# A change to a kernel

A Trainium2 kernel in Tile for eight cores. Each change is traced through the code before it is run; then its result is given, and at the end why.

## The inputs

From the reference program:

~~~python
kernel_name = 'mk_adj_resnorm_d2_adj_r2_7dd7e8'
~~~

The reference program's inputs, by name, type and shape, before any split over the cores:

~~~text
x: bfloat16 [64, 128, 128]
adj: bfloat16 [64, 128, 128]
nodemask: bfloat16 [64, 128]
L0_gnn_W1: bfloat16 [5, 128, 256]
L0_gnn_b1: bfloat16 [5, 256]
L0_gnn_W2: bfloat16 [5, 256, 128]
L0_gnn_b2: bfloat16 [5, 128]
L0_gnn_fusion_w: bfloat16 [5]
L1_gnn_weight: bfloat16 [5, 128, 128]
L1_gnn_w_ih: bfloat16 [384, 128]
L1_gnn_w_hh: bfloat16 [384, 128]
L1_gnn_b_ih: bfloat16 [384]
L1_gnn_b_hh: bfloat16 [384]
~~~

## The kernel

This version passes the check below.

~~~python
import ml_dtypes
import numpy as np
from concourse import bass, mybir
AF = mybir.ActivationFunctionType
ALU = mybir.AluOpType
BF = mybir.dt.bfloat16
F32 = mybir.dt.float32
GROUPS = [
    list(range(25)),
    [0, 1, 2, 3, 4, 5, 6, 7, 8],
    [0, 9, 10, 11, 12, 13, 14],
    [6, 7, 8, 12, 13, 14],
    [3, 4, 5, 9, 10, 11],
]
NG = [32, 9, 7, 6, 6]
EO = [0, 32, 41, 48, 54]
NE = 60
CO = [0, 256, 328, 384, 432]
NC = 480
AO = [0, 72, 128, 176]
NB, D, N, L = 8, 128, 128, 5
EPS = 1e-5
CB = 2
NCH = NB // CB
CW = CB * N
PERIOD = 5680.0
STEP = dict(tp=0, hn=331, agg=754, Wn=886, Wr=1017, ag=1086, Wz=1148, Cr=1567, Cn=1698, Cz=1829, r=2014, z=2370,
            rh=2837, zc=2906, zh=3269, id=3383, n=4146, t1=4733, hN=5141)
def input_shard_spec():
    all8 = ("core_a", "core_b", "hbm")
    return {"x": (all8, None, None), "adj": (all8, None, None), "nodemask": (all8, None)}
def _constants():
    sel = np.zeros((32, NE), np.float32)
    mem = np.zeros((32, NE), np.float32)
    for g, idx in enumerate(GROUPS):
        for k, i in enumerate(idx):
            sel[i, EO[g] + k] = 1
            mem[idx, EO[g] + k] = 1
    c32 = np.concatenate([sel, np.tile(np.eye(32), (1, 4))], 1)
    ca = np.zeros((128, 316), np.float32)
    ca[:, 0:128] = np.eye(128)
    ca[:, 128:188] = np.tile(mem, (4, 1))
    ca[:, 188:316] = np.kron(np.eye(4), np.ones((32, 32)))
    blk = np.kron(np.eye(4, dtype=np.float32), np.ones((32, NE), np.float32))
    ind = np.zeros((5, 504), np.float32)
    for g in range(5):
        ind[g, CO[g] : CO[g] + 8 * NG[g]] = 1
    rs = np.zeros((128, 4, 2, 72), np.float32)
    sc = np.zeros((128, 4, 2, 128), np.float32)
    for g in range(1, 5):
        n = NG[g]
        for h in range(2):
            for q in range(4):
                for k, i in enumerate(GROUPS[g]):
                    row = (4 * h + q) * n + k
                    rs[32 * q + i, g - 1, h, row] = 1
                    sc[row, g - 1, h, 32 * q + i] = 1
    to = lambda a: np.ascontiguousarray(a).astype(ml_dtypes.bfloat16)
    return to(c32), to(ca), to(blk), to(ind), to(rs.reshape(128, -1)), to(sc.reshape(128, -1)[0:72])
class _Bank:
    def __init__(self, name, dtype, reserve=0):
        self.name, self.dtype, self.reserve = name, dtype, reserve
        self.users, self.left, self.bank, self.tile = [], 0, None, None
    def __getitem__(self, key):
        return self.tile[key]
class _Plan:
    LAT = {"PE": 200, "ACT": 155, "DVE": 150, "POOL": 180, "SP": 0}
    def __init__(self, pool):
        self.pool, self.ops, self.last_w, self.readers, self.avail = pool, [], {}, {}, {}
    def op(self, eng, dur, reads, writes, fn, bias=0.0, target=None, tt=False):
        i = len(self.ops)
        deps = set()
        for k in reads:
            deps.update(self.last_w.get(k, ()))
        for k in writes:
            deps.update(self.last_w.get(k, ()))
            deps.update(self.readers.get(k, ()))
        t0 = max([self.avail.get(k, 0.0) for k in reads if not isinstance(k, _Bank)] + [0.0])
        self.ops.append(dict(w=writes, eng=eng, dur=dur, deps=deps, fn=fn, t0=t0, bias=bias, target=target, tt=tt,
                             banks={k for k in list(reads) + list(writes) if isinstance(k, _Bank)}))
        for k in writes:
            if self.readers.get(k):
                self.last_w[k], self.readers[k] = [i], []
            else:
                self.last_w.setdefault(k, []).append(i)
        for k in reads:
            self.readers.setdefault(k, []).append(i)
        for k in self.ops[i]["banks"]:
            k.users.append(i)
            k.left += 1
    def _lat(self, a, b):
        if (a, b) in self.order:
            return 0
        ea, eb = self.ops[a]["eng"], self.ops[b]["eng"]
        x = 80 * self.ops[b]["tt"] + 60 * (self.ops[a]["tt"] and ea != eb)
        if ea == eb:
            return {"PE": 0, "SP": 0}.get(ea, 130) + x
        return self.LAT[ea] + x
    def run(self, nbanks=8):
        ops = self.ops
        n = len(ops)
        self.order = set()
        for eng in ("PE", "ACT", "DVE", "POOL"):
            seq = sorted((i for i in range(n) if ops[i]["eng"] == eng and ops[i]["target"] is not None),
                         key=lambda j: ops[j]["target"])
            for a, b in zip(seq, seq[1:]):
                if a not in ops[b]["deps"]:
                    ops[b]["deps"].add(a)
                    self.order.add((a, b))
        succ = [[] for _ in range(n)]
        for i, o in enumerate(ops):
            for d in o["deps"]:
                succ[d].append(i)
        bl = [0.0] * n
        left = [len(x) for x in succ]
        stack = [i for i in range(n) if not left[i]]
        topo = []
        while stack:
            i = stack.pop()
            topo.append(i)
            for d in ops[i]["deps"]:
                left[d] -= 1
                if not left[d]:
                    stack.append(d)
        for i in topo:
            bl[i] = ops[i]["dur"] + max([bl[s] + self._lat(i, s) for s in succ[i]] + [0.0])
        prio = [bl[i] + ops[i]["bias"] for i in range(n)]
        end, start = [None] * n, [None] * n
        ndep = [len(o["deps"]) for o in ops]
        ready = {i: ops[i]["t0"] for i in range(n) if ndep[i] == 0}
        free = {}
        banks = {b: 0.0 for b in range(nbanks)}
        done = 0
        while done < n:
            best = None
            for eng in {ops[i]["eng"] for i in ready}:
                cand = []
                for i, r in ready.items():
                    o = ops[i]
                    if o["eng"] != eng:
                        continue
                    est = max(r, free.get(eng, 0.0))
                    new = [b for b in o["banks"] if b.bank is None]
                    if new:
                        if len(banks) < len(new) + max(b.reserve for b in new):
                            continue
                        est = max(est, sorted(banks.values())[len(new) - 1])
                    cand.append((est, i))
                if not cand:
                    continue
                m = min(c[0] for c in cand)
                i = max((c[1] for c in cand if c[0] <= m + 15), key=lambda j: prio[j])
                est = next(c[0] for c in cand if c[1] == i)
                if best is None or est < best[0]:
                    best = (est, i)
            assert best is not None, "no bank"
            est, i = best
            o = ops[i]
            for b in o["banks"]:
                if b.bank is None:
                    k = min(banks, key=lambda j: banks[j])
                    del banks[k]
                    b.bank = k
            start[i], end[i] = est, est + o["dur"]
            free[o["eng"]] = end[i]
            del ready[i]
            done += 1
            for b in o["banks"]:
                b.left -= 1
                if b.left == 0:
                    banks[b.bank] = max(end[u] + self.LAT[ops[u]["eng"]] for u in b.users)
            for s in succ[i]:
                ndep[s] -= 1
                if ndep[s] == 0:
                    ready[s] = max([ops[s]["t0"]] + [end[d] + self._lat(d, s) for d in ops[s]["deps"]])
        self.end, self.start, self.end_ = max(end), start, end
        for i in sorted(range(n), key=lambda j: (start[j], j)):
            for b in ops[i]["banks"]:
                if b.tile is None:
                    b.tile = self.pool.tile([128, 512 if b.dtype == F32 else 1024], b.dtype, name=b.name,
                                            tag=f"bank{b.bank}", bufs=1)
            ops[i]["fn"]()
def kernel(tc, ins, outs):
    nc = tc.nc
    V, S, T, G = nc.vector, nc.scalar, nc.tensor, nc.gpsimd
    out = outs[0]
    consts = _constants()
    c32_d, ca_d, blk_d, ind_d, rs_d, sc_d = [
        nc.inline_tensor(a, name=n) for a, n in zip(consts, ("k_32", "k_a", "k_blk", "k_ind", "k_rs", "k_sc"))
    ]
    x_d, adj_d = ins["x"], ins["adj"]
    from contextlib import ExitStack
    with ExitStack() as st:
        cp = st.enter_context(tc.sbuf_pool(name="const", bufs=1))
        pp = st.enter_context(tc.psum_pool(name="ps", bufs=1))
        plan = _Plan(pp)
        op = plan.op
        cnt = [0]
        def sb(shape, dtype=BF, name="t"):
            cnt[0] += 1
            return cp.tile(shape, dtype, name=f"{name}_{cnt[0]}")
        def psf(name, reserve=0):
            cnt[0] += 1
            return _Bank(f"{name}_{cnt[0]}", F32, reserve)
        def psb(name, reserve=0):
            cnt[0] += 1
            return _Bank(f"{name}_{cnt[0]}", BF, reserve)
        S.preload_act_table_set("natural_log_exp_and_others")
        adj32 = sb([32, NB, 32], name="adj32")
        c32 = sb([32, 188], name="c32")
        ca = sb([128, 316], name="ca")
        blk = sb([128, 240], name="blk")
        ind = sb([5, 504], name="ind")
        rs_t = sb([128, 4, 2, 72], name="rs")
        sc_t = sb([72, 4, 2, 128], name="sc")
        x_sb = sb([128, NB, D], name="x_sb")
        xq = sb([128, 2, D], name="xq")
        adj_sb = sb([128, NB, N], name="adj_sb")
        W1 = sb([128, 5, 256], name="W1")
        W2 = sb([128, 5, 2, D], name="W2")
        b1 = sb([5, 256], name="b1")
        b2 = sb([5, D], name="b2")
        fw = sb([128, 5], name="fw")
        wl = sb([128, L, D], name="wl")
        wih = sb([128, 3, D], name="wih")
        whh = sb([128, 3, D], name="whh")
        brow = sb([6, D], name="brow")
        maskb = sb([128, NB, N], name="maskb")
        sy, sa, sg = nc.sync, nc.scalar, nc.gpsimd
        sy.dma_start(out=adj32[:], in_=adj_d[:, 0:32, 0:32].rearrange("b i j -> i b j"))
        sa.dma_start(out=c32[:], in_=c32_d[:])
        sy.dma_start(out=ca[:], in_=ca_d[:])
        sa.dma_start(out=blk[:], in_=blk_d[:])
        xv = x_d[:, 0:32, :].rearrange("(h q) n d -> q n h d", h=2)
        for q in range(4):
            sy.dma_start(out=xq[32 * q : 32 * q + 32, :, :], in_=xv[q])
        sa.dma_start(out=W1[:], in_=ins["L0_gnn_W1"][:].rearrange("g d h -> d g h"))
        sg.dma_start(out=b1[:], in_=ins["L0_gnn_b1"][:])
        sg.dma_start(out=ind[:], in_=ind_d[:])
        sg.dma_start(out=fw[:], in_=ins["L0_gnn_fusion_w"][:].unsqueeze(0).broadcast_to([128, 5]))
        sg.dma_start(out=b2[:], in_=ins["L0_gnn_b2"][:])
        sy.dma_start(out=W2[:], in_=ins["L0_gnn_W2"][:].rearrange("g (p k) d -> p g k d", k=2))
        sy.dma_start(out=rs_t[:], in_=rs_d[:].rearrange("p (g h m) -> p g h m", g=4, h=2))
        sy.dma_start(out=sc_t[:], in_=sc_d[:].rearrange("p (g h m) -> p g h m", g=4, h=2))
        sy.dma_start(out=x_sb[:], in_=x_d[:].rearrange("b n d -> n b d"))
        sy.dma_start(out=whh[:], in_=ins["L1_gnn_w_hh"][:].rearrange("(p k) d -> p k d", k=3))
        sy.dma_start(out=wih[:], in_=ins["L1_gnn_w_ih"][:].rearrange("(p k) d -> p k d", k=3))
        sy.dma_start(out=wl[:], in_=ins["L1_gnn_weight"][:].rearrange("l d e -> (l d) e").rearrange("(p k) e -> p k e", k=5))
        sy.dma_start(out=adj_sb[:], in_=adj_d[:].rearrange("b n d -> n b d"))
        sg.dma_start(out=brow[0:3, :], in_=ins["L1_gnn_b_ih"][:].rearrange("(k p) -> k p", k=3))
        sg.dma_start(out=brow[3:6, :], in_=ins["L1_gnn_b_hh"][:].rearrange("(k p) -> k p", k=3))
        sy.dma_start(
            out=maskb[:].rearrange("p b n -> p (b n)"),
            in_=ins["nodemask"][:].rearrange("b n -> (b n)").unsqueeze(0).broadcast_to([128, NB * N]),
        )
        plan.avail.update(
            adj32=3000, c32=3400, ca=3300, blk=3900, xq=5300, W1=5500, b1=4500, ind=5500, fw=6500, b2=7000,
            W2=6900, rs=7400, sc=7900, x_sb=8700, whh=9100, wih=9500, wl=10100, adj_sb=10900, brow=9000,
            maskb=12000,
        )
        ident, memq, bdones = ca[:, 0:128], ca[:, 128:188], ca[:, 188:316]
        sel, eye4 = c32[:, 0:60], c32[:, 60:188]
        rs, sc = rs_t[:], sc_t[:]
        one32 = sb([32, 2 * NE], name="one32")
        eps_t = sb([128, 1], F32, name="eps_t")
        tiny_t = sb([128, 1], F32, name="tiny_t")
        nhalf = sb([128, 2], F32, name="nhalf")
        Hs = sb([128, 2, 512], name="Hs")
        at2 = sb([72, 256], name="at2")
        V.memset(one32[:], 1.0)
        V.memset(tiny_t[:], 1e-18)
        V.memset(eps_t[:], EPS)
        G.memset(nhalf[:], -0.5)
        G.memset(Hs[:, :, NC:512], 0.0)
        G.memset(at2[:, 224:256], 0.0)
        pe_rate = [0.833]
        pe = lambda cols: pe_rate[0] * cols
        act = lambda cols, nap=0, sbuf=False: (92 if sbuf else 50) + 0.833 * cols + 93 * nap
        dvp = lambda cols, nap=0: 65 + 1.04 * cols + 65 * nap
        dvb = lambda cols: 68 + 0.52 * cols
        dv4 = lambda cols, nap=0: 70 + 0.26 * cols + 65 * nap
        gp = psf("gp")
        def f():
            gv = gp[:, 0 : 2 * NE].rearrange("p (h e) -> p h e", h=2)
            T.matmul(gv, eye4, sel.unsqueeze(1).broadcast_to([32, 2, NE]), start=True, stop=False, skip_group_check=True)
            for b in range(NB):
                q, h = b % 4, b // 4
                T.matmul(gv[32 * q : 32 * q + 32, h, :], adj32[:, b, :], sel, start=False, stop=True,
                         skip_group_check=True, tile_position=(0, 32 * q))
        op("PE", pe(600), ["adj32", "c32"], [gp], f)
        adT_p = psb("adT_p")
        def f():
            for b in range(NB):
                T.transpose(adT_p[0:32, 32 * b : 32 * b + 32], adj32[:, b, :], ident[0:32, 0:32])
        op("PE", pe(8 * 32), ["adj32", "ca"], [adT_p], f)
        adT = sb([32, NB, 32], name="adT")
        op("ACT", act(256), [adT_p], ["adT"], lambda: S.copy(adT[:].rearrange("p b i -> p (b i)"), adT_p[0:32, 0:256]))
        P = sb([128, 2, NE], name="P")
        op("DVE", dvp(120), [gp, "ca"], ["P"],
           lambda: V.tensor_tensor(P[:], gp[:, 0 : 2 * NE].rearrange("p (h e) -> p h e", h=2),
                                   memq.unsqueeze(1).broadcast_to([128, 2, NE]), ALU.mult))
        dbp = psf("dbp")
        op("PE", pe(120), ["P", "ca"], [dbp],
           lambda: T.matmul(dbp[:, 0 : 2 * NE], bdones, P[:].rearrange("p h e -> p (h e)"), start=True, stop=True))
        dpp = psf("dpp")
        op("PE", pe(120), ["c32"], [dpp],
           lambda: T.matmul(dpp[:, 0 : 2 * NE], eye4, one32[:], start=True, stop=False, skip_group_check=True))
        def f():
            dpv = dpp[:, 0 : 2 * NE].rearrange("p (h e) -> p h e", h=2)
            for b in range(NB):
                q, h = b % 4, b // 4
                T.matmul(dpv[32 * q : 32 * q + 32, h, :], adT[:, b, :], memq[0:32, :], start=False, stop=True,
                         skip_group_check=True, tile_position=(0, 32 * q))
        op("PE", pe(480), ["adT", "ca"], [dpp], f)
        l1 = sb([128, 2 * NE], F32, name="l1")
        l2 = sb([128, 2 * NE], F32, name="l2")
        op("ACT", act(120, 1), [dpp], ["l2"], lambda: S.activation(l2[:], dpp[:, 0 : 2 * NE], AF.Ln, bias=tiny_t[:]))
        op("ACT", act(120, 1), [dbp], ["l1"], lambda: S.activation(l1[:], dbp[:, 0 : 2 * NE], AF.Ln, bias=tiny_t[:]))
        P2 = sb([128, 2 * NE], name="P2")
        P3 = sb([128, 2, NE], name="P3")
        op("DVE", dvp(120), ["P", dpp], ["P2"],
           lambda: V.scalar_tensor_tensor(P2[:], dpp[:, 0 : 2 * NE], 0.0, P[:].rearrange("p h e -> p (h e)"),
                                          ALU.not_equal, ALU.mult))
        op("DVE", dvp(120), ["P2", dbp], ["P3"],
           lambda: V.scalar_tensor_tensor(P3[:].rearrange("p h e -> p (h e)"), dbp[:, 0 : 2 * NE], 0.0, P2[:],
                                          ALU.not_equal, ALU.mult))
        pe4 = sb([128, 2, 4, NE], name="pe4")
        blkv = blk[:].rearrange("p (q e) -> p q e", q=4)
        lt = sb([128, 2 * NE], F32, name="lt")
        op("DVE", dvp(120), ["l1", "l2"], ["lt"], lambda: V.tensor_tensor(lt[:], l1[:], l2[:], ALU.add))
        op("DVE", dvb(480), ["P3", "blk"], ["pe4"],
           lambda: V.tensor_tensor(pe4[:], P3[:].unsqueeze(2).broadcast_to([128, 2, 4, NE]),
                                   blkv.unsqueeze(1).broadcast_to([128, 2, 4, NE]), ALU.mult))
        rr = sb([128, 2, NE], name="rr")
        op("ACT", act(120, 0, True), ["lt"], ["rr"],
           lambda: S.activation(rr[:].rearrange("p h e -> p (h e)"), lt[:], AF.Exp, scale=-0.5))
        E = sb([128, 2, 4, NE], name="E")
        op("DVE", dvb(480), ["pe4", "rr"], ["E"],
           lambda: V.tensor_tensor(E[:], pe4[:], rr[:].unsqueeze(2).broadcast_to([128, 2, 4, NE]), ALU.mult))
        up = psf("up")
        us = sb([128, NB, NE], name="us")
        def f():
            for h in range(2):
                T.matmul(up[:, 240 * h : 240 * h + 240], xq[:, h, :], E[:, h].rearrange("p q e -> p (q e)"),
                         start=True, stop=True)
        op("PE", pe(480), ["xq", "E"], [up], f)
        op("DVE", dvp(240), [up], ["us0"],
           lambda: V.tensor_copy(us[:, 0:4].rearrange("p b e -> p (b e)"), up[:, 0:240]))
        op("ACT", act(240), [up], ["us1"],
           lambda: S.copy(us[:, 4:8].rearrange("p b e -> p (b e)"), up[:, 240:480]))
        hp = [psf("hp0"), psf("hp1")]
        for k in range(2):
            op("PE", pe(NC), ["b1", "ind"], [hp[k]],
               lambda k=k: T.matmul(hp[k][:, 0:NC], b1[:, k::2], ind[:, 0:NC], start=True, stop=False,
                                    skip_group_check=True))
            def f(k=k):
                for g in range(5):
                    n = NG[g]
                    T.matmul(hp[k][:, CO[g] : CO[g] + 8 * n], W1[:, g, k::2],
                             us[:, :, EO[g] : EO[g] + n], start=False, stop=True, skip_group_check=True)
            op("PE", pe(NC), ["W1", "us0", "us1"], [hp[k]], f)
        op("ACT", act(NC), [hp[0]], ["Hs0"], lambda: S.activation(Hs[:, 0, 0:NC], hp[0][:, 0:NC], AF.Relu))
        op("DVE", dvp(NC), [hp[1]], ["Hs1"],
           lambda: V.tensor_scalar(Hs[:, 1, 0:NC], hp[1][:, 0:NC], 0.0, None, ALU.max))
        mx = sb([128, 1], F32, name="mx")
        nmx = sb([128, 1], F32, name="nmx")
        ew = sb([128, 5], F32, name="ew")
        sw = sb([128, 1], F32, name="sw")
        rw = sb([128, 1], F32, name="rw")
        nw = sb([128, 5], F32, name="nw")
        W2n = sb([128, 5, 2, D], name="W2n")
        dg = sb([5, 5], F32, name="dg")
        nwc = sb([5, 1], F32, name="nwc")
        b2n = sb([5, D], name="b2n")
        AX = mybir.AxisListType.X
        op("DVE", 75, ["fw"], ["mx"], lambda: V.reduce_max(mx[:], fw[:], axis=AX))
        op("DVE", 75, ["mx"], ["nmx"], lambda: V.tensor_scalar(nmx[:], mx[:], -1.0, None, ALU.mult))
        op("ACT", 200, ["fw", "nmx"], ["ew"], lambda: S.activation(ew[:], fw[:], AF.Exp, bias=nmx[:]))
        op("DVE", 75, ["ew"], ["sw"], lambda: V.reduce_sum(sw[:], ew[:], axis=AX))
        op("DVE", 75, ["sw"], ["rw"], lambda: V.reciprocal(rw[:], sw[:]))
        op("DVE", 135, ["ew", "rw"], ["nw"], lambda: V.tensor_scalar(nw[:], ew[:], rw[:], None, ALU.mult))
        for g in range(5):
            op("DVE", dv4(256, 1), ["W2", "nw"], ["W2n"],
               lambda g=g: V.tensor_scalar(W2n[:, g], W2[:, g], nw[:, g : g + 1], None, ALU.mult))
        op("DVE", 75, ["nw", "ca"], ["dg"], lambda: V.tensor_tensor(dg[:], nw[0:5, :], ident[0:5, 0:5], ALU.mult))
        op("DVE", 75, ["dg"], ["nwc"], lambda: V.reduce_sum(nwc[:], dg[:], axis=AX))
        op("DVE", dv4(128, 1), ["nwc", "b2"], ["b2n"], lambda: V.tensor_scalar(b2n[:], b2[:], nwc[:], None, ALU.mult))
        E0 = sb([128, 2, 4, 32], name="E0")
        op("POOL", 350, ["E"], ["E0"], lambda: G.tensor_copy(E0[:], E[:, :, :, 0:32]))
        ap_ = psf("ap_")
        def f():
            for g in range(1, 5):
                n = NG[g]
                for h in range(2):
                    o = AO[g - 1] + 4 * n * h
                    T.matmul(ap_[0:72, o : o + 4 * n], rs[:, g - 1, h, :], E[:, h, :, EO[g] : EO[g] + n],
                             start=True, stop=True)
        op("PE", pe(8 * 36), ["rs", "E"], [ap_], f)
        op("ACT", act(224), [ap_], ["at2"], lambda: S.copy(at2[:, 0:224], ap_[0:72, 0:224]))
        sp0, sp1 = psf("sp0"), psf("sp1")
        for k in range(2):
            def f(k=k):
                for c in range(2):
                    T.matmul(sp0[:, 128 * c : 128 * c + 128], Hs[:, k, 128 * c : 128 * c + 128], W2n[:, 0, k, :],
                             start=(k == 0 and c == 0), stop=(k == 1), skip_group_check=True)
            op("PE", pe(256), ["W2n", f"Hs{k}"], [sp0], f)
        for k in range(2):
            def f(k=k):
                for g in range(1, 5):
                    T.matmul(sp1[0:72, 128 * (g - 1) : 128 * g], Hs[:, k, CO[g] : CO[g] + 72], W2n[:, g, k, :],
                             start=(k == 0 and g == 1), stop=(k == 1), skip_group_check=True)
            op("PE", pe(512), ["W2n", f"Hs{k}"], [sp1], f)
        s0 = sb([128, 2, D], name="s0")
        s1 = sb([72, 4, D], name="s1")
        op("DVE", dvp(256), [sp0], ["s0"], lambda: V.tensor_copy(s0[:].rearrange("p c d -> p (c d)"), sp0[:, 0:256]))
        op("ACT", act(512), [sp1], ["s1"], lambda: S.copy(s1[:].rearrange("p c d -> p (c d)"), sp1[0:72, :]))
        rp0, rp1 = psf("rp0"), psf("rp1")
        def f():
            for c in range(2):
                T.matmul(rp0[:, 128 * c : 128 * c + 128], ind[:, 128 * c : 128 * c + 128], b2n[:],
                         start=(c == 0), stop=False, skip_group_check=True)
        op("PE", pe(256), ["ind", "b2n"], [rp0], f)
        def f():
            for g in range(1, 5):
                T.matmul(rp1[0:72, 128 * (g - 1) : 128 * g], ind[:, CO[g] : CO[g] + 72], b2n[:],
                         start=(g == 1), stop=False, skip_group_check=True)
        op("PE", pe(512), ["ind", "b2n"], [rp1], f)
        def f():
            for c in range(2):
                T.matmul(rp0[:, 128 * c : 128 * c + 128], E0[:, c].rearrange("p q i -> p (q i)"), s0[:, c, :],
                         start=False, stop=True, skip_group_check=True)
        op("PE", pe(256), ["E0", "s0"], [rp0], f)
        def f():
            for g in range(1, 5):
                T.matmul(rp1[0:72, 128 * (g - 1) : 128 * g], at2[:, AO[g - 1] : AO[g - 1] + 72], s1[:, g - 1, :],
                         start=False, stop=True, skip_group_check=True)
        op("PE", pe(512), ["at2", "s1"], [rp1], f)
        r0 = sb([128, 2, D], name="r0")
        r1 = sb([72, 4, D], name="r1")
        op("DVE", dvp(256), [rp0], ["r0"],
           lambda: V.tensor_scalar(r0[:].rearrange("p c d -> p (c d)"), rp0[:, 0:256], 0.0, None, ALU.max))
        op("ACT", act(512), [rp1], ["r1"],
           lambda: S.activation(r1[:].rearrange("p c d -> p (c d)"), rp1[0:72, :], AF.Relu))
        hT0 = sb([128, NB, N], name="hT0")
        bs = sb([128, 2, 6], F32, name="bs")
        mv = sb([128, 2, 2], F32, name="mv")
        lv = sb([128, 2], F32, name="lv")
        rv = sb([128, 2], F32, name="rv")
        x1q = sb([128, 2, D], name="x1q")
        for h in range(2):
            fp = psf("fp")
            fo = lambda fp=fp: fp[:, 0:128]
            op("PE", pe(128), ["ca", "xq"], [fp],
               lambda fo=fo, h=h: T.matmul(fo(), ident, xq[:, h, :], start=True, stop=False, skip_group_check=True))
            op("PE", pe(128), ["ca", "r0"], [fp],
               lambda fo=fo, h=h: T.matmul(fo(), ident, r0[:, h, :], start=False, stop=False, skip_group_check=True))
            def f(fo=fo, h=h):
                for g in range(1, 5):
                    T.matmul(fo(), sc[:, g - 1, h, :], r1[:, g - 1, :], start=False, stop=(g == 4),
                             skip_group_check=True)
            op("PE", pe(512), ["sc", "r1"], [fp], f)
            op("DVE", 200, [fp], [f"bs{h}"], lambda fo=fo, h=h: V.bn_stats(bs[:, h, :], fo()))
            op("DVE", 75, [f"bs{h}"], [f"mv{h}"], lambda h=h: V.bn_aggr(mv[:, h, :], bs[:, h, :]))
            op("DVE", 70, [f"mv{h}"], [f"lv{h}"],
               lambda h=h: V.tensor_scalar(lv[:, h : h + 1], mv[:, h, 1:2], EPS, None, ALU.add))
            op("POOL", 500, [f"lv{h}"], [f"rv{h}"],
               lambda h=h: G.tensor_tensor(rv[:, h : h + 1], lv[:, h : h + 1], nhalf[:, 0:1], ALU.pow))
            op("DVE", dvp(128, 2), [fp, f"mv{h}", f"rv{h}"], [f"x1q{h}"],
               lambda fo=fo, h=h: V.tensor_scalar(x1q[:, h, :], fo(), mv[:, h, 0:1], rv[:, h : h + 1],
                                                  ALU.subtract, ALU.mult))
            x1tp = psb("x1tp")
            op("PE", pe(128), [f"x1q{h}", "ca"], [x1tp],
               lambda x1tp=x1tp, h=h: T.transpose(x1tp[:, 0:128], x1q[:, h, :], ident))
            op("DVE", 65 + 0.52 * 100, [x1tp], [("hT", -1, 2 * h), ("hT", -1, 2 * h + 1)],
               lambda x1tp=x1tp, h=h: V.tensor_copy(
                   hT0[:, 4 * h : 4 * h + 4, 0:25],
                   x1tp[:, 0:128].rearrange("p (b n) -> p b n", b=4)[:, :, 0:25]))
        bsx = sb([128, NB, 6], F32, name="bsx")
        mvx = sb([128, NB, 2], F32, name="mvx")
        lvx = sb([128, NB], F32, name="lvx")
        rvx = sb([128, NB], F32, name="rvx")
        xn = sb([128, NB, D], name="xn")
        for b in range(NB):
            op("DVE", 200, ["x_sb"], [f"bsx{b}"], lambda b=b: V.bn_stats(bsx[:, b, :], x_sb[:, b, :]))
            op("DVE", 75, [f"bsx{b}"], ["mvx"], lambda b=b: V.bn_aggr(mvx[:, b, :], bsx[:, b, :]))
        op("ACT", 190, ["mvx"], ["lvx"], lambda: S.activation(lvx[:], mvx[:, :, 1], AF.Ln, bias=eps_t[:]))
        op("ACT", 100, ["lvx"], ["rvx"], lambda: S.activation(rvx[:], lvx[:], AF.Exp, scale=-0.5))
        xtp = psb("xtp")
        for b in range(NB):
            op("DVE", dv4(128, 2), ["x_sb", "mvx", "rvx"], [f"xn{b}"],
               lambda b=b: V.tensor_scalar(xn[:, b, :], x_sb[:, b, :], mvx[:, b, 0:1], rvx[:, b : b + 1],
                                           ALU.subtract, ALU.mult))
            op("PE", pe(128), [f"xn{b}", "ca"], [xtp],
               lambda b=b: T.transpose(xtp[:, 128 * b : 128 * b + 128], xn[:, b, :], ident))
        op("ACT", act(824), [xtp], ["hT0b"],
           lambda: S.copy(hT0[:, :, 25:128], xtp[:].rearrange("p (b n) -> p b n", b=NB)[:, :, 25:128]))
        wt_p = psb("wt_p")
        def f():
            for k in range(3):
                T.transpose(wt_p[:, 128 * k : 128 * k + 128], whh[:, k, :], ident)
                T.transpose(wt_p[:, 384 + 128 * k : 512 + 128 * k], wih[:, k, :], ident)
        op("PE", pe(768), ["whh", "wih", "ca"], [wt_p], f)
        wT = sb([128, 2, 3, D], name="wT")
        for a in range(2):
            op("ACT", act(384), [wt_p], [f"wT{a}"],
               lambda a=a: S.copy(wT[:, a].rearrange("p a d -> p (a d)").rearrange("e (p k) -> e k p", k=3),
                                  wt_p[:, 384 * a : 384 * a + 384].rearrange("e (k p) -> e k p", k=3)))
        wl_p = psb("wl_p")
        def f():
            for l in range(L):
                T.transpose(wl_p[:, 128 * l : 128 * l + 128], wl[:, l, :], ident)
        op("PE", pe(640), ["wl", "ca"], [wl_p], f)
        wlT = sb([128, L, D], name="wlT")
        op("ACT", act(640), [wl_p], ["wlT"],
           lambda: S.copy(wlT[:].rearrange("e l d -> e (l d)").rearrange("e (p k) -> e k p", k=5),
                          wl_p[:, 0:640].rearrange("e (k p) -> e k p", k=5)))
        wc = sb([128, L, 3, D], name="wc")
        for l in range(L):
            wcp = psf("wcp")
            op("PE", pe(384), ["wlT", "wT1"], [wcp],
               lambda l=l, wcp=wcp: T.matmul(wcp[:, 0:384], wlT[:, l, :], wT[:, 1].rearrange("p k d -> p (k d)"),
                                             start=True, stop=True))
            op("ACT", act(384), [wcp], [f"wc{l}"],
               lambda l=l, wcp=wcp: S.copy(wc[:, l].rearrange("p k d -> p (k d)"), wcp[:, 0:384]))
        bt_p = psb("bt_p")
        op("PE", pe(6), ["brow", "ca"], [bt_p], lambda: T.transpose(bt_p[:, 0:6], brow[:], ident[0:6, 0:6]))
        bcol = sb([128, 6], F32, name="bcol")
        op("DVE", 70, [bt_p], ["bcol"], lambda: V.tensor_copy(bcol[:], bt_p[:, 0:6]))
        brz = sb([128, 2], F32, name="brz")
        op("DVE", 70, ["bcol"], ["brz"], lambda: V.tensor_tensor(brz[:], bcol[:, 0:2], bcol[:, 3:5], ALU.add))
        binary = sb([128, NB, N], name="binary")
        op("DVE", dv4(1024), ["adj_sb"], ["binary"],
           lambda: V.tensor_scalar(binary[:].rearrange("p b n -> p (b n)"), adj_sb[:].rearrange("p b n -> p (b n)"),
                                   0.0, None, ALU.not_equal))
        op("ACT", 1283, ["rvx", "ew", "rr"], ["sigtab"],
           lambda: S.preload_act_table_set("sigmoid_and_others"))
        pe_rate[0] = 0.5
        hcur = [hT0[:, CB * c : CB * c + CB, :] for c in range(NCH)]
        flat = lambda t: t.rearrange("p b n -> p (b n)")
        def layer(l, c):
            def o(step, eng, dur, reads, writes, fn, tt=False):
                op(eng, dur, reads, writes, fn, target=PERIOD * (l + c / NCH) + STEP[step], tt=tt)
            hT = hcur[c]
            hTf = flat(hT)
            hk = [("hT", l - 1, c)] + (["hT0b"] if l == 0 else [])
            bt, bc, br, bz, bb = psb("tp"), psf("agp"), psf("pr"), psf("pz"), psf("phn")
            kw = dict(skip_group_check=True)
            hn_sb = sb([128, CB, N], name="hn_sb")
            ag, r, z, rh, zc, zh, n_, t1 = [sb([128, CW], name=k) for k in ("ag", "r", "z", "rh", "zc", "zh", "n_", "t1")]
            hN = sb([128, CB, N], name="hN")
            def f():
                for i in range(CB):
                    T.transpose(bt[:, 128 * i : 128 * i + 128], hT[:, i, :], ident)
            o("tp", "PE", pe(CW), hk + ["ca"], [bt], f)
            o("hn", "ACT", act(CW), [bt], [("hn", l, c)], lambda: S.copy(flat(hn_sb[:]), bt[:, 0:CW]))
            def f():
                for i in range(CB):
                    T.matmul(bc[:, 128 * i : 128 * i + 128], hn_sb[:, i, :], binary[:, CB * c + i, :],
                             start=True, stop=True)
            o("agg", "PE", pe(CW), [("hn", l, c), "binary"], [bc], f)
            o("ag", "DVE", dvp(CW), [bc], [("ag", l, c)], lambda: V.tensor_copy(ag[:], bc[:, 0:CW]))
            o("Wr", "PE", pe(CW), hk + ["wT0"], [br],
              lambda: T.matmul(br[:, 0:CW], wT[:, 0, 0, :], hTf, start=True, stop=False, **kw))
            o("Wz", "PE", pe(CW), hk + ["wT0"], [bz],
              lambda: T.matmul(bz[:, 0:CW], wT[:, 0, 1, :], hTf, start=True, stop=False, **kw))
            o("Wn", "PE", pe(CW), hk + ["wT0"], [bb],
              lambda: T.matmul(bb[:, 0:CW], wT[:, 0, 2, :], hTf, start=True, stop=True, **kw))
            o("Cr", "PE", pe(CW), [("ag", l, c), f"wc{l}"], [br],
              lambda: T.matmul(br[:, 0:CW], wc[:, l, 0, :], ag[:], start=False, stop=True, **kw))
            o("Cz", "PE", pe(CW), [("ag", l, c), f"wc{l}"], [bz],
              lambda: T.matmul(bz[:, 0:CW], wc[:, l, 1, :], ag[:], start=False, stop=True, **kw))
            o("Cn", "PE", pe(CW), [("ag", l, c), f"wc{l}"], [bb],
              lambda: T.matmul(bb[:, CW : 2 * CW], wc[:, l, 2, :], ag[:], start=False, stop=False, **kw))
            o("r", "ACT", act(CW, 1), [br, "brz", "sigtab"], [("r", l, c)],
              lambda: S.activation(r[:], br[:, 0:CW], AF.Sigmoid, bias=brz[:, 0:1]))
            o("rh", "DVE", dvp(CW, 1), [bb, ("r", l, c), "bcol"], [("rh", l, c)],
              lambda: V.scalar_tensor_tensor(rh[:], bb[:, 0:CW], bcol[:, 5:6], r[:], ALU.add, ALU.mult))
            o("z", "ACT", act(CW, 1), [bz, "brz", "sigtab"], [("z", l, c)],
              lambda: S.activation(z[:], bz[:, 0:CW], AF.Sigmoid, bias=brz[:, 1:2]))
            o("id", "PE", pe(CW), [("rh", l, c), "ca"], [bb],
              lambda: T.matmul(bb[:, CW : 2 * CW], ident, rh[:], start=False, stop=True, **kw))
            o("zc", "POOL", 363, [("z", l, c)], [("zc", l, c)],
              lambda: G.tensor_scalar(zc[:], z[:], -1.0, 1.0, ALU.mult, ALU.add))
            o("zh", "POOL", 625, hk + [("z", l, c)], [("zh", l, c)], lambda: G.tensor_tensor(zh[:], z[:], hTf, ALU.mult))
            o("n", "ACT", act(CW, 1), [bb, "bcol", "sigtab"], [("n", l, c)],
              lambda: S.activation(n_[:], bb[:, CW : 2 * CW], AF.Tanh, bias=bcol[:, 2:3]))
            o("t1", "DVE", dvb(CW), [("n", l, c), ("zc", l, c)], [("t1", l, c)],
              lambda: V.tensor_tensor(t1[:], n_[:], zc[:], ALU.mult), True)
            o("hN", "DVE", dvb(CW), [("t1", l, c), ("zh", l, c)], [("hT", l, c)],
              lambda: V.tensor_tensor(flat(hN[:]), t1[:], zh[:], ALU.add), True)
            hcur[c] = hN[:]
        for l in range(L):
            for c in range(NCH):
                layer(l, c)
        every = sb([128, 4, 8, 256], name="every")
        ov = out[:].rearrange("(r c b) (k s) d -> c (b k) r (s d)", r=8, c=4, s=2)
        cc = st.enter_context(tc.collective(replica_groups=[list(range(8))], shared_outs=[every[:]], sems=4))
        sems = list(cc.sems)
        def tail(c):
            bias = 300.0 * (4 - c)
            o = lambda *a: op(*a, bias=bias)
            hT = hcur[c]
            hm = sb([128, 2, N], name="hm")
            o("DVE", dvb(256), [("hT", L - 1, c), "maskb"], [("hm", c)],
              lambda: V.tensor_tensor(hm[:], hT, maskb[:, 2 * c : 2 * c + 2, :], ALU.mult))
            yp = psf("yp")
            hmv = hm[:].rearrange("p b (k s) -> p s (b k)", s=2)
            x1v = hT0[:, 2 * c : 2 * c + 2, :].rearrange("p b (k s) -> p s (b k)", s=2)
            def f():
                for s in range(2):
                    T.matmul(yp[:, 128 * s : 128 * s + 128], x1v[:, s], ident, start=(s == 0), stop=False,
                             skip_group_check=True)
            o("PE", pe(256), [("hT", -1, c), "hT0b", ("hT", L - 1, c), "ca"], [yp], f)
            def f():
                for s in range(2):
                    T.matmul(yp[:, 128 * s : 128 * s + 128], hmv[:, s], ident, start=False, stop=True,
                             skip_group_check=True)
            o("PE", pe(256), [("hm", c), "ca"], [yp], f)
            bo = sb([128, 2, 6], F32, name="bo")
            mo = sb([128, 2, 2], F32, name="mo")
            for s in range(2):
                o("DVE", 200, [yp], [("bo", c, s)], lambda s=s: V.bn_stats(bo[:, s, :], yp[:, 128 * s : 128 * s + 128]))
                o("DVE", 75, [("bo", c, s)], [("mo", c)], lambda s=s: V.bn_aggr(mo[:, s, :], bo[:, s, :]))
            ro = sb([128, 2], F32, name="ro")
            o("DVE", 70, [("mo", c)], [("ro", c)], lambda: V.tensor_scalar(ro[:], mo[:, :, 1], EPS, None, ALU.add))
            rq = sb([128, 2], F32, name="rq")
            o("POOL", 500, [("ro", c)], [("rq", c)], lambda: G.tensor_tensor(rq[:], ro[:], nhalf[:], ALU.pow))
            o_sb = sb([128, 2, D], name="o_sb")
            for s in range(2):
                o("DVE", dvp(128, 2), [yp, ("mo", c), ("rq", c)], [("o", c)],
                  lambda s=s: V.tensor_scalar(o_sb[:, s, :], yp[:, 128 * s : 128 * s + 128], mo[:, s, 0:1],
                                              rq[:, s : s + 1], ALU.subtract, ALU.mult))
            def f():
                cc.remote_dma_broadcast_einops(every[:, c], o_sb[:].rearrange("p s d -> p (s d)"),
                                               remote_sem=sems[c], repeat="R p f -> S p R f")
                cc.wait_inc(sems[c], 16, acquire=[every[:, c]])
                nc.sync.dma_start(out=ov[c], in_=every[:, c])
            o("POOL", 300, [("o", c)], [("every", c)], f)
            o("SP", 3000, [("every", c)], ["out"], lambda: None)
        for c in range(4):
            tail(c)
        ET = mybir.EngineType
        with tc.manual_schedule(engines={ET.PE, ET.Activation, ET.DVE, ET.Pool}):
            plan.run()
~~~

## The check

Each version is built for the chip and then run in the instruction-level simulator with its race detector on. The run must end, and the outputs must be finite and agree with the reference within bounds. A version can fail by a data race, a semaphore race, a deadlock, NaN or inf, wrong values, a read of memory that it has not written, or a refusal by the build. The simulator fills memory that was never written with NaN and refuses most reads of bytes that still belong to an earlier tile. Tile gives a tile its slot at its first write; tiles of one tag take their slots in the order in which the code first writes them, while other ready work may be reordered; a deadlock over slots is found when the kernel is built. The race detector takes semaphore waits and drains, with what follows from them, as order. Queue order serves between TensorE's matmuls and transposes, except in the row-tile case below; on another engine it does not order a compute instruction's write after an earlier compute instruction's read, whatever the distance. It also counts as data races, when nothing orders them, two engines on one PSUM bank and 32-partition quadrant, reads included; two matmuls from different row tiles of one tiling mode into one bank and quadrant; and two Pool instructions in which different Q7 cores both read or both write the same 16 partitions, the cores being counted from each operand's start partition. A wait on an engine's compute instruction covers its earlier compute instructions. Most reads of SBUF or PSUM bytes last written under another tensor's name are refused, padding included.

## Change 1, to the kernel above

~~~diff
--- before.py
+++ after.py
@@ -1,6 +1,7 @@
 import ml_dtypes
 import numpy as np
 from concourse import bass, mybir
+from concourse.replica_groups import PhysicalAddress, get_dma_mask_from_physical, logical_to_physical_core_id
 AF = mybir.ActivationFunctionType
 ALU = mybir.AluOpType
 BF = mybir.dt.bfloat16
@@ -57,6 +58,10 @@
                     sc[row, g - 1, h, 32 * q + i] = 1
     to = lambda a: np.ascontiguousarray(a).astype(ml_dtypes.bfloat16)
     return to(c32), to(ca), to(blk), to(ind), to(rs.reshape(128, -1)), to(sc.reshape(128, -1)[0:72])
+def _route(arm):
+    rank = arm.logical % 8
+    to = PhysicalAddress.from_phys(logical_to_physical_core_id(arm.logical - rank))
+    return rank, to, get_dma_mask_from_physical(arm.pa.phys, to.phys)
 class _Bank:
     def __init__(self, name, dtype, reserve=0):
         self.name, self.dtype, self.reserve = name, dtype, reserve
@@ -631,9 +636,16 @@
                   lambda s=s: V.tensor_scalar(o_sb[:, s, :], yp[:, 128 * s : 128 * s + 128], mo[:, s, 0:1],
                                               rq[:, s : s + 1], ALU.subtract, ALU.mult))
             def f():
-                cc.remote_dma_broadcast_einops(every[:, c], o_sb[:].rearrange("p s d -> p (s d)"),
-                                               remote_sem=sems[c], repeat="R p f -> S p R f")
-                cc.wait_inc(sems[c], 16, acquire=[every[:, c]])
+                for arm in tc.SwitchCoreId([mybir.EngineType.Pool], n=128):
+                    rank, to, mask = _route(arm)
+                    cc.remote_dma(every[:, c, rank, :], o_sb[:].rearrange("p s d -> p (s d)"), remote_sem=sems[c],
+                                  pid=to.pnc, routing_id=to.rid, dma_engine_mask=mask)
+                    if rank == 0:
+                        total = 0
+                        for k in range(8):
+                            me = PhysicalAddress.from_phys(logical_to_physical_core_id(arm.logical + k))
+                            total += get_dma_mask_from_physical(me.phys, to.phys).bit_count()
+                        cc.wait_inc(sems[c], total, acquire=[every[:, c]])
                 nc.sync.dma_start(out=ov[c], in_=every[:, c])
             o("POOL", 300, [("o", c)], [("every", c)], f)
             o("SP", 3000, [("every", c)], ["out"], lambda: None)
~~~

### Trace

**1. The hunks.**
- Hunk 1 imports `PhysicalAddress`, `get_dma_mask_from_physical` and `logical_to_physical_core_id`. It touches no buffer.
- Hunk 2 adds `_route(arm)`, which returns `rank = arm.logical % 8`, the address of core `arm.logical - rank`, and a DMA mask.
- Hunk 3 is in `tail(c)`. The broadcast and the wait for 16 become a Pool switch over 128 core ids with one `cc.remote_dma` per arm, into `every[:, c, rank, :]`. Only the `rank == 0` arm waits on `sems[c]`. The `nc.sync.dma_start(out=ov[c], in_=every[:, c])` stays outside the switch.

**2. Names in hunk 1.** Each imported name is used in `_route` or in the new `f`. Their definitions are not printed. `bit_count()` needs an integer mask, and whether the helper returns one is not shown either.

**3. Route arithmetic.** For logical 0, rank = 0 and the target is core 0. For logical 3, rank = 3 and the target is core 0. For logical 7, rank = 7 and the target is core 0. For logical 13 in a larger node, rank = 5 and the target is core 8. For logical 127, rank = 7 and the target is core 120. In the eight-core run every arm that is taken therefore sends to core 0, including core 0 to itself. No arm sends anywhere else.

**4. Shapes.** `every` is `[128, 4, 8, 256]`, so `every[:, c, rank, :]` is `[128, 256]`. The source is `o_sb` as `[128, 2, 128]`, flattened to `[128, 256]`, bf16 on both sides. Rank 0 fills row 0, rank 3 row 3 and rank 7 row 7 of core 0's tile. The eight destinations are disjoint, and c = 0..3 selects disjoint quarters. On core 0 nothing overlaps and nothing is left out.

**5. Does the data layout still match the output?** `ov` comes from `"(r c b) (k s) d -> c (b k) r (s d)"` with r = 8, and its dims are `(b k) = 128`, r, `(s d) = 256`. `every[:, c]` is `[128, 8, 256]`. The old `"R p f -> S p R f"` placed the sender index at the same place as `rank`. Core 0's result therefore has the intended order.

**6. Semaphore count on core 0.** In the rank 0 arm `arm.logical` is the base, so k = 0..7 covers senders base+0 to base+7, all with `to` equal to the base core. The sum takes one `bit_count` per sender, using the same function and target as the sender's mask in `_route`. If each engine in a mask posts one increment, as the Trainium skill describes for the participating engines of a DMA, the total is what the eight transfers deliver. The old constant 16 was for a different primitive with its own engine choice, so the new sum need not equal it. Whether `cc.remote_dma` posts exactly one per mask bit is not visible.

**7. Can different increments meet that wait early?** The wait is for the full sum of all eight senders, and each `sems[c]` serves one c only. A partial set cannot reach the total if step 6's counting holds. c = 0 uses `sems[0]`, c = 2 uses `sems[2]` and c = 3 uses `sems[3]`. No sharing arises.

**8. Who waits on cores 1 to 7?** The line `if rank == 0:` is decided for each arm while tracing. For rank 1, rank 4 and rank 7 the arm holds only the `cc.remote_dma`. No `cc.wait_inc` and no acquire is emitted there. With no wait there is also nothing to hang on, so these cores proceed.

**9. Who writes `every` on cores 1 to 7?** The old primitive had an S dimension in `"S p R f"`, so all eight cores received the rows. Now the sends of step 3 all land on core 0. The other possible writers are:
- `every = sb([128, 4, 8, 256], name="every")` only creates the tile.
- No `memset` names it; the memsets cover `one32`, `tiny_t`, `eps_t`, `nhalf`, `Hs` and `at2`.
- On these cores the two remaining uses are the `shared_outs=[every[:]]` argument and the DMA to `ov[c]`.

So on rank 4, for instance, none of the 128 × 4 × 8 × 256 elements of `every` is written, its own row included, because rank 4's own piece also goes to core 0.

**10. Who reads it there?** `nc.sync.dma_start(out=ov[c], in_=every[:, c])` is indented under `f`, after the `for arm` body, so it runs on all eight cores. On ranks 1 to 7 it reads 128 × 8 × 256 bf16 elements for each c, all of them in memory that has never been written. The const pool gives every tile its own name through `cnt`, with `bufs=1`, so there is no earlier tile whose finite data could be standing in that space. The bytes are the simulator's NaN fill, and they are copied into `out` on those cores.

**11. Could the read be harmless because only core 0's output counts?** The printed check asks that outputs be finite, and it also names a read of unwritten memory as a failure in itself. Nothing printed limits the comparison to core 0, and the passing code went to the trouble of giving every core all rows. Which cores' outputs are collected is not shown, so some chance of a pass remains.

**12. Order on core 0 between the wait and the output DMA.** The acquire names `every[:, c]` in the rank 0 arm, and the sync DMA reads that region afterwards. Tile has a recorded access from which to derive the wait. How a dependency made in one arm is carried out of the switch is the builder's affair and is not printed.

**13. Neighbours on Pool.** Before the send stands the `ALU.pow` on `rq`; `o_sb` is written by VectorE. The send reads `o_sb`, and its tile name is fresh for each c, so nothing overwrites it afterwards. The added space is nil.

**14. Weighing.** The arithmetic, shapes and count for core 0 hold as far as the lines show. The certain fault is on cores 1 to 7: the output DMA reads `every`, which nothing wrote, for all four c and on every schedule. The NaN in `out` is the consequence of that read, so the read comes first; a report naming only the NaN is the close alternative. The forecast is a failure by a read of memory that was never written.

Verdict before the run: it reads memory that it has not written, or goes out of bounds (chance of passing: 23 in 100).

### Result

The version read memory that it had not written, or went out of bounds.

~~~text
concourse.bass_interp.WorkerFailure: Worker process crashed during simulation: 7 (exit code 1)
Worker 7 raised RuntimeError: Attempt to read data for sbuf tensor every_395_400 (id: 275) accessed memory that's uninitialized
~~~

## Why change 1 failed

Another version passed the same check. Against the failing version:

~~~diff
--- before.py
+++ after.py
@@ -275,9 +275,11 @@
         V.memset(one32[:], 1.0)
         V.memset(tiny_t[:], 1e-18)
         V.memset(eps_t[:], EPS)
+        every = sb([128, 4, 8, 256], name="every")
         G.memset(nhalf[:], -0.5)
         G.memset(Hs[:, :, NC:512], 0.0)
         G.memset(at2[:, 224:256], 0.0)
+        G.memset(every[:].rearrange("p c r f -> p (c r f)").bitcast(F32), 0.0)
         pe_rate = [0.833]
         pe = lambda cols: pe_rate[0] * cols
         act = lambda cols, nap=0, sbuf=False: (92 if sbuf else 50) + 0.833 * cols + 93 * nap
@@ -597,7 +599,6 @@
         for l in range(L):
             for c in range(NCH):
                 layer(l, c)
-        every = sb([128, 4, 8, 256], name="every")
         ov = out[:].rearrange("(r c b) (k s) d -> c (b k) r (s d)", r=8, c=4, s=2)
         cc = st.enter_context(tc.collective(replica_groups=[list(range(8))], shared_outs=[every[:]], sems=4))
         sems = list(cc.sems)
~~~

By `_route`, `to` is the core with logical id `arm.logical - rank`, so all eight cores send `o_sb` to core 0 of the group. Cores 1 to 7 receive nothing in `every`, and no other printed line writes that tile. Yet `nc.sync.dma_start(out=ov[c], in_=every[:, c])` stands after the switch and runs on every core.

Missing data does not hold that DMA back. Here `cc.wait_inc` only declares a count; after the join a reader waits for the largest total, and the join pads the other arms up to it. On core 6 the DMA therefore reads bytes never written, and worker 7 reports "uninitialized" for `every_395_400`. The deciding rule, no read of unwritten memory, is the check's and the message's.

The first hunk allocates `every` early and zeroes it with `G.memset`; the second removes the later allocation, so the memset tile is the one used. This only silences the read: cores 1 to 7 would still store zeros, not the result. In the kernel before change 1 the broadcast pushed every sender's row to every core.

On a chip, core 0's result would not be touched by this fault, while cores 1 to 7 would store stale SBUF (not run). Whether anything consumes their `out` is not printed, so harm stays open.

The trace in hindsight. Steps 3, 9 and 10 decided it, and the cause is right. Step 1 is false: "Only the `rank == 0` arm waits on `sems[c]`" – that arm only declares a count, and the DMA after the join waits. Step 8's "there is also nothing to hang on" is false for the same reason: the DMA waits there too, and the join's padding meets it. Step 10's "they are copied into `out`" is false: the read was refused. Step 14's "The NaN in `out` is the consequence of that read" is false likewise: no NaN reached `out`.

Step 6's one-increment-per-mask-bit guess rested on unseen code; the near version's pass, with the same sum, supports it in the simulator. Step 11's doubt is likely settled: that version passes with zeros on cores 1 to 7, so their outputs seem not to be compared. Step 12's doubt is answered by the join rule.

To carry over. When an all-to-all broadcast becomes sends to one core, list for each other core who writes the receive buffer, and check whether its readers still run there.
